# A change to a kernel

A Trainium2 kernel in raw Bass. Each change is traced through the code before it is run; then its result is given, and at the end why.

## The inputs

From the reference program:

~~~python
kernel_name = 'mk_decoder_preln_d2_seqx_r8_7fb845'
~~~

The reference program's inputs, by name, type and shape:

~~~text
x: float32 [64, 64, 256]
ctx_2048: float32 [64, 64, 256]
L0_attn_mu_r: float32 [256]
L0_attn_mu_k: float32 [256]
L0_attn_mu_v: float32 [256]
L0_attn_wkv_w: float32 [256]
L0_attn_wkv_u: float32 [256]
L0_attn_Wr: float32 [256, 256]
L0_attn_Wk: float32 [256, 256]
L0_attn_Wv: float32 [256, 256]
L0_attn_Wo: float32 [256, 256]
L0_xattn_w_in: float32 [192, 64]
L0_xattn_b_in: float32 [192]
L0_xattn_w_out: float32 [64, 64]
L0_xattn_b_out: float32 [64]
L0_xattn_w_ct: float32 [64, 64]
L0_xattn_b_ct: float32 [64]
L0_ffn_w_gate_up: float32 [2048, 256]
L0_ffn_w_proj: float32 [256, 1024]
L1_attn_Wq: float32 [256, 256]
L1_attn_bq: float32 [256]
L1_attn_Wk: float32 [256, 256]
L1_attn_bk: float32 [256]
L1_attn_Wv: float32 [256, 256]
L1_attn_bv: float32 [256]
L1_attn_Wo: float32 [256, 256]
L1_attn_bo: float32 [256]
L1_ffn_Wr: float32 [256, 8]
L1_ffn_Wg: float32 [8, 256, 256]
L1_ffn_Wu: float32 [8, 256, 256]
L1_ffn_Wd: float32 [8, 256, 256]
~~~

## The kernel

This version passes the check below. Parts that the changes do not touch are left out, as marked.

~~~python
from contextlib import ExitStack
import numpy as np
import concourse.bass as bass
from concourse import mybir
F32 = mybir.dt.float32
BF16 = mybir.dt.bfloat16
ALU = mybir.AluOpType
ACT = mybir.ActivationFunctionType
AX = mybir.AxisListType
P = 128
SEQS, T, D = 64, 64, 256
PAIRS = SEQS * T // P
NT = D // P
S2 = P // T
HW = 8
HD = T // HW
NH = 16
# ... lines 18 to 21 left out
GROUP = 64
E8 = 8
PARTS_R = 2
REGION = SEQS * T // PARTS_R
BLOCKS = 2 * REGION // P + E8 - 1
EPS_LN = 1e-5
EPS_F32 = float(np.finfo(np.float32).eps)
# ... lines 29 to 34 left out
C_EPS = C_LOWER + E8 * E8
C_MHALF = C_EPS + 1
C_ONE = C_MHALF + 1
C_BEFORE = C_ONE + 1
C_ONES = C_BEFORE + P
C_UPTO = C_ONES + P
# ... lines 41 to 48 stand in the diff
    c[:, C_ID:C_ID + P] = np.eye(P)
    for h in range(8):
        c[row // DH == h, C_H16 + h] = DH ** -0.5
    for mt in range(NT):
        i = mt * P + row[:, None]
        j = mt * BAND + np.arange(WIN)[None, :]
        c[:, C_BAND + mt * WIN:C_BAND + (mt + 1) * WIN] = np.where(abs(i - j) <= BAND, 0.0, -BIG)
    c[:, C_CAUSAL:C_CAUSAL + T] = np.where(np.arange(T)[None, :] <= row[:, None] % T, 0.0, -BIG)
    i, j = np.divmod(np.arange(E8 * E8), E8)
    c[:, C_LOWER:C_LOWER + E8 * E8] = (j < i).astype(np.float32)[None, :]
    c[:, C_EPS] = EPS_LN
    c[:, C_MHALF] = -0.5
    c[:, C_ONE] = 1.0
    c[:, C_BEFORE:C_BEFORE + P] = np.triu(np.ones((P, P)), 1)
    c[:, C_ONES:C_ONES + P] = 1.0
# ... lines 64 to 71 stand in the diff
def wait(eng, sem, value):
    if isinstance(value, int) and value <= 0:
        return
    eng.wait_ge(sem, value)
def over(eng, n, step):
    step(0, 0, True, False)
# ... lines 78 to 83 left out
def by_parity(i, u, each=16):
    return ((i - u) * (each // 2)) + each if not isinstance(i, int) else (i // 2 + 1) * each
def broadcast_row(dram, offset, n):
    return bass.AP(dram.tensor, offset, [[0, P], [1, n]])
def by_tile(to, vector):
    return [(to[:, t:t + 1], vector[t * P:(t + 1) * P].rearrange("(p a) -> p a", a=1)) for t in range(NT)]
class Core:
    def __init__(self, nc, ctx):
# ... lines 92 to 95 left out
        self.c = self.sb("const_sb", [P, C_ALL])
        self.ps = ctx.enter_context(nc.psum_tensor("ps", [P, 8, 512], F32))
# ... lines 98 to 100 left out
    def sb(self, name, shape, dt=F32, ctx=None):
        return (ctx or self.ctx).enter_context(self.nc.sbuf_tensor(name, shape, dt))
    def sem(self, name):
        self.sems.append(self.nc.alloc_semaphore(name=name))
        return self.sems[-1]
# ... lines 106 to 110 left out
def normalise(nc, v, core, out, p, width=1):
    last = None
    for w in range(width):
        last = nc.vector.tensor_scalar(out[:, w, :] if width > 1 else out,
                                       core.x[:, p + w, :], core.stat[:, p + w, 0:1],
                                       core.stat[:, p + w, 1:2], ALU.subtract, ALU.mult)
    return last
class Finish:
    def __init__(self, core, name, ctx):
        self.core = core
# ... lines 121 to 124 left out
        self.made = core.sem(f"{name}_made")
        self.rstd = core.sem(f"{name}_rstd")
    def statistics(self, nc, v, p, u):
        v.wait_ge(self.made, nth(p, 3, 1))
        nc.vector.bn_stats(self.bst[:], self.xnew[u][:]).then_inc(self.made, 1)
        v.wait_ge(self.made, nth(p, 3, 2))
        nc.vector.tensor_scalar(self.core.x[:, p, :], self.xnew[u][:], 1.0, None, ALU.mult)
        nc.vector.bn_aggr(self.agg[:], self.bst[:]).then_inc(self.made, 1)
    def reciprocal_std(self, nc, g, p):
        g.wait_ge(self.made, nth(p, 3, 3))
# ... lines 135 to 141 left out
def begin_loads(core, name, loads):
    landed = core.nc.alloc_semaphore(name=name)
    with core.nc.Block() as block:
        @block.sync
        def _(sp):
            for to, of in loads:
                sp.dma_start(to, of).then_inc(landed, 16)
    return landed, 16 * len(loads)
def load_x(core, x_dram, const_dram, first, others, zeros, tiles):
    nc = core.nc
    parts, each = 4, PAIRS // 4
    with ExitStack() as ctx:
        bst = core.sb("load_bst", [P, PAIRS, 6], ctx=ctx)
        var = core.sb("load_var", [P, PAIRS], ctx=ctx)
        landed = [core.sem(f"load_x{i}") for i in range(parts)]
        consts, cleared = core.sem("load_constants"), core.sem("load_cleared")
# ... lines 158 to 160 left out
        rows = x_dram.rearrange("(n s) t d -> (s t) n d", s=S2)
# ... lines 162 to 164 left out
        with nc.Block() as block:
            @block.sync
            def _(sp):
                sp.dma_start(core.c[:], const_dram).then_inc(consts, 16)
                for to, of in first:
                    sp.dma_start(to, of).then_inc(weights[0], 16)
# ... lines 171 to 180 left out
            def _(a):
                for i in range(parts):
                    a.dma_start(core.x[:, i * each:(i + 1) * each, :],
                                rows[:, i * each:(i + 1) * each, :]).then_inc(landed[i], 16)
                for i in range(1, len(tiles), 2):
                    a.wait_ge(turned, i + 1)
                    to, of = copy_tile(i)
                    nc.scalar.activation(to, of, ACT.Copy).then_inc(copied[1], 1)
            @block.vector
            def _(v):
                for z in zeros:
                    nc.vector.memset(z, 0.0).then_inc(cleared, 1)
                for p in range(PAIRS):
                    if p % each == 0:
                        v.wait_ge(landed[p // each], 16)
# ... lines 196 to 203 left out
            def _(g):
                g.wait_ge(cleared, len(zeros))
                for to, of in others:
                    g.dma_start(to, of).then_inc(weights[1], 16)
# ... lines 208 to 214 left out
def wide_attention(core, name, ctx_dram, w=None):
    nc, c, ps = core.nc, core.c, core.ps
    banded = w is not None
    NHS = S2 * HW
# ... lines 219 to 226 left out
    ROWS = 6
    PARTS = 3
    R_MAX = 96
    MX = HW * NT
    with ExitStack() as ctx:
        def sb(n, shape, dt=F32):
            return core.sb(f"{name}_{n}", shape, dt, ctx=ctx)
        def sem(n):
            return core.sem(f"{name}_{n}")
        def per_buffer(n):
            return [[sem(f"{n}{u}{s}") for s in range(S2)] for u in range(2)]
# ... lines 238 to 240 left out
        parts = sb("parts", [P, 2, PARTS, D], BF16)
        rest = sb("rest", [P, 2, D])
        scratch = [core.nc.dram_tensor(f"{name}_rows{u}", (2, P, ROWS, D), BF16).ap() for u in range(2)]
        qp = [[sb(f"qp{u}{s}", [P, HW, D], BF16) for s in range(S2)] for u in range(2)]
        kp = [[sb(f"kp{u}{s}", [P, HW, D], BF16) for s in range(S2)] for u in range(2)]
# ... lines 246 to 255 left out
        on = sb("on", [P, D])
# ... lines 257 to 280 left out
        with nc.Block() as block:
            @block.sync
            def _(sp):
                def load_context(p, u):
                    if banded:
                        wait(sp, gated, 2 * (p - 1))
                        to = enc[u][:]
                    else:
                        wait(sp, v_made, p - 1)
                        to = qk[u][:, 1, :]
                    sp.dma_start(to, ctx_dram.rearrange("(n s) t d -> n (s t) d", s=S2)[p]).then_inc(landed[u], 16)
                def store(p, u):
                    sp.wait_ge(left_over, 2 * (p + 1))
                    at = 0
                    for part, n in Q_ROWS:
                        src = parts[:, 0, part, :].rearrange("p (a d) -> p a d", a=1).broadcast_to([P, n, D])
                        sp.dma_start(scratch[u][0, :, at:at + n, :], src).then_inc(stored[u], 16)
                        at += n
                    at = 0
                    for n in K_ROWS:
                        sp.dma_start(scratch[u][1, :, at:at + n, :], parts[:, 1, 0:n, :]).then_inc(stored[u], 16)
                        at += n
                def place(p, u, s):
                    if s == 0:
                        sp.wait_ge(stored[u], by_parity(p, u, 96))
                    else:
                        wait(sp, scores_t, idx(p - 2, HW * (s + 1)))
                    for m, to in enumerate((qp, kp)):
                        for a in range(QUADS // 2):
                            src = scratch[u][m].rearrange("(g h d) r x -> h (d r) g x", g=QUAD, h=QUADS)[s * QUADS // 2 + a]
                            sp.dma_start(to[u][s][0:ROWS * HD, a * QUAD:(a + 1) * QUAD, :], src).then_inc(placed[u][s], 16)
                def place_maxima(p, u, s):
                    sp.wait_ge(max_kept, run(p, s) + 1)
                    for part in range(PARTS):
                        row = qp[u][s][R_MAX + part:R_MAX + part + 1, :, :].rearrange("a h (m n) -> a (h m) n", n=P)
                        sp.dma_start(row, mrow[s][part * MX:(part + 1) * MX, :]).then_inc(rows_in[u][s], 16)
# ... lines 317 to 332 left out
                sp.wait_ge(preset, 1)
# ... lines 334 to 708 left out
def gated_mlp(core, name, chunks, gate_w, up_w, down_w, router=None, out_dram=None, landed=None):
    nc, c, ps = core.nc, core.c, core.ps
    moe = router is not None
    C = chunks
    BANK_G, BANK_D, BANK_X, BANK_L = 0, 2, 4, 5
    TURN, EVAC, ROUTE = (2, 3, 4) if moe else (0, 0, 2)
    with ExitStack() as ctx:
        def sb(n, shape, dt=F32):
            return core.sb(f"{name}_{n}", shape, dt, ctx=ctx)
        def sem(n):
            return core.sem(f"{name}_{n}")
# ... lines 720 to 726 left out
        if moe:
# ... lines 728 to 734 left out
            logits, routed, route_exp, added = sem("logits"), sem("routed"), sem("route_exp"), sem("added")
            left = [sem(f"out_left{u}") for u in range(2)]
            ROUTED = 12
        else:
            parts = [sb(f"parts{u}", [P, 3, NT, P], BF16) for u in range(2)]
# ... lines 740 to 744 left out
            squared, summed, ms_made, inv_made = sem("squared"), sem("summed"), sem("ms"), sem("inv")
# ... lines 746 to 749 left out
        with nc.Block() as block:
            @block.tensor
            def _(pe):
# ... lines 753 to 758 left out
                def gate_up(p, u, j):
# ... lines 760 to 763 left out
                    rows = [xt[u][:, kt, :] for kt in range(NT)] if moe else [parts[u][:, n, kt, :] for n in range(3) for kt in range(NT)]
# ... lines 765 to 820 left out
            def _(a):
                def keep_x(p, u):
# ... lines 823 to 826 left out
                    to = xt[u if moe else 0]
# ... lines 828 to 857 left out
            def _(v):
# ... lines 859 to 868 left out
                def first_rest(p, u):
                    v.wait_ge(x_ready, p + 1)
                    wait(v, left_over, 2 * p)
                    nc.vector.tensor_tensor(rest[:], xt[0][:], parts[u][:, 0, :, :], ALU.subtract).then_inc(left_over, 1)
                def last_part(p, u):
                    v.wait_ge(rounded, p + 1)
                    nc.vector.tensor_tensor(parts[u][:, 2, :, :], rest[:], parts[u][:, 1, :, :], ALU.subtract).then_inc(left_over, 1)
                def add_expert(p, u, j):
                    v.wait_ge(downed, idx(p, j) + 1)
                    if j == 0:
                        v.wait_ge(routed, nth(p, ROUTED, ROUTED))
                        wait(v, left[u], by_parity(p - 2, u) if not isinstance(p, int) or p >= 2 else 0)
                        old = core.x[:, p, :]
                    else:
                        v.wait_ge(added, idx(p, j))
                        old = acc[u][:]
                    nc.vector.scalar_tensor_tensor(out=acc[u][:], in0=ps[:, BANK_D + j % 2, 0:D], scalar=wt[u][:, j:j + 1],
                                                   in1=old, op0=ALU.mult, op1=ALU.add).then_inc(added, 1)
# ... lines 887 to 911 left out
                def mean_square(p):
                    v.wait_ge(summed, p + 1)
                    nc.vector.tensor_scalar(ms[:], ps[:, BANK_L, 0:1], 1.0 / FF, 4 * EPS_F32, ALU.mult, ALU.add).then_inc(ms_made, 1)
                def new_x(p, u):
                    v.wait_ge(inv_made, p + 1)
                    v.wait_ge(downed, idx(p, C))
                    nc.vector.scalar_tensor_tensor(out=fin.xnew[u][:], in0=ps[:, BANK_D + u, 0:D], scalar=inv[:],
                                                   in1=core.x[:, p, :], op0=ALU.mult, op1=ALU.add).then_inc(fin.made, 1)
# ... lines 920 to 964 left out
            if moe:
                @block.sync
                def _(sp):
                    def step(p, u, first, last):
                        sp.wait_ge(added, idx(p, C))
                        sp.dma_start(out_dram.rearrange("(n s) t d -> n (s t) d", s=S2)[p], acc[u][:]).then_inc(left[u], 16)
                    over(sp, PAIRS, step)
                    for u in range(2):
                        sp.wait_ge(left[u], 16 * (PAIRS // 2))
            else:
                @block.gpsimd
                def _(g):
                    def step(p, u, first, last):
                        for j in range(C):
# ... lines 979 to 982 left out
                            if j == 0:
                                wait(g, summed, p)
# ... lines 985 to 995 left out
WIDE = 1024
TERNARY_SETS = 2 * FF // P * D // WIDE + NT * FF // WIDE
def load_ternary(core, ctx, w_gu, w_proj):
    nat = core.sb("tern_rows", [P, TERNARY_SETS, WIDE], ctx=ctx)
    loads, gu_sets = [], TERNARY_SETS - NT
    for i in range(TERNARY_SETS):
        if i < gu_sets:
            rows = WIDE // D
            src = w_gu.rearrange("(r p) d -> p r d", p=P)[:, i * rows:(i + 1) * rows, :]
# ... lines 1005 to 1008 left out
def ternary_weights(core, ctx, nat, landed):
    nc, ps = core.nc, core.ps
# ... lines 1011 to 1015 left out
    with ExitStack() as stage:
        sb = lambda n, shape, dt=F32: core.sb(f"tern_{n}", shape, dt, ctx=stage)
        half = sb("half", [P, sets, wide], BF16)
        quant = sb("quant", [P, sets, wide], BF16)
        total, thr, nthr = (sb(n, [P, wide // GROUP]) for n in ("total", "thr", "nthr"))
        scale = sb("scale", [P, wide // GROUP], BF16)
        up, dn, q = (sb(n, [P, wide], BF16) for n in ("up", "dn", "q"))
# ... lines 1023 to 1025 left out
        halved, steps, added, turned, copied, id_made = (
            core.sem(f"tern_{n}") for n in ("halved", "steps", "added", "turned", "copied", "ident"))
        tiles = []
        for r in range(gu_rows):
            for kt in range(NT):
                at = r * D + kt * P
                tiles.append((gu_t[:, kt, r * P:(r + 1) * P], at // wide, at % wide))
# ... lines 1033 to 1038 left out
        with nc.Block() as block:
            @block.vector
            def _(v):
                nc.vector.tensor_copy(ident[:], core.ident).then_inc(id_made, 1)
                for i in range(sets):
                    done = lambda k: v.wait_ge(steps, nth(i, PER, k))
                    v.wait_ge(halved, i + 1)
                    nc.vector.tensor_reduce(total[:], groups(half[:, i, :]), AX.X, ALU.add, apply_absolute_value=True).then_inc(steps, 1)
                    done(1)
                    nc.vector.tensor_scalar(scale[:], total[:], 1.0 / GROUP, floor, ALU.mult, ALU.max).then_inc(steps, 1)
# ... lines 1049 to 1057 left out
                    wait(v, added, 2 * (i - 1))
                    nc.vector.tensor_tensor(groups(wh[i % 2][:]), groups(q[:]), spread(scale[:]), ALU.mult).then_inc(steps, 1)
            @block.gpsimd
            def _(g):
                for i in range(sets):
                    g.wait_ge(steps, nth(i, PER, PER))
                    wait(g, added, 2 * i)
                    nc.gpsimd.tensor_tensor(diff[:], wh[i % 2][:], half[:, i, :], ALU.subtract).then_inc(added, 1)
                    g.wait_ge(added, 2 * i + 1)
                    nc.gpsimd.tensor_tensor(quant[:, i, :], half[:, i, :], diff[:], ALU.add).then_inc(added, 1)
            @block.tensor
            def _(pe):
                pe.wait_ge(id_made, 1)
                for n, (_, i, at) in enumerate(tiles):
                    pe.wait_ge(added, 2 * (i + 1))
                    wait(pe, copied, n - 7)
                    nc.tensor.transpose(ps[:, n % 8, 0:P // 2].bitcast(BF16), quant[:, i, at:at + P], ident[:]).then_inc(turned, 1)
# ... lines 1075 to 1090 left out
            loads.append((gu[:, t, :, m * D:(m + 1) * D], of[:, t * P:(t + 1) * P, :].rearrange("e k f -> k e f")))
        loads.append((down[:, t, :, :], wd[:, t * P:(t + 1) * P, :].rearrange("e k f -> k e f")))
    return (router, gu, down), loads
ROWS = BLOCKS * P
ROW = D + 2
CLEAR = 13
# ... lines 1097 to 1131 stand in the diff
    TURNED = {i + 1: [PP + i] for i in range(PP)}
    LOGITS = {i + 2: [PP + i] for i in range(PP)}
    FULL = {(k + 1) * G + 1: PER + k for k in range(PER)}
    EXPS = {n + 1: g for n, g in FULL.items()}
    RANKS = {n + 2: g for n, g in FULL.items()}
    PLACES = {n + 3: g for n, g in FULL.items()}
# ... lines 1138 to 1143 stand in the diff
        def sem(n):
            return core.sem(f"{name}_{n}")
        row = [sb(f"row{k}", [P, PAIRS, ROW]) for k in range(2)]
        xt = [sb(f"xt{u}", [P, NT, P]) for u in range(2)]
        z, ex, prob, rank, chosen, wts, t1, t2 = (
            sb(n, [P, G, E8]) for n in ("z", "ex", "prob", "rank", "chosen", "wts", "t1", "t2"))
        sel, first, second = (sb(n, [P, GROUPS, G, E8]) for n in ("sel", "first", "second"))
        s1, s2 = (sb(n, [P, PP, E8]) for n in ("s1", "s2"))
        start = [sb(f"start{k}", [P, PP]) for k in range(2)]
# ... lines 1153 to 1155 left out
        at = [sb(f"at{k}", [P, PAIRS], I32) for k in range(2)]
        tokens, over_start, n_blocks, upto, ends = (
            sb("tokens", [P, E8]), sb("over_start", [P, E8, REGION // P]), sb("n_blocks", [P, E8]),
            sb("upto", [P, E8, E8]), sb("ends", [P, E8]))
        begin = sb("begin", [P, E8])
        past, expert_f, expert_c = sb("past", [P, BLOCKS, E8]), sb("expert_f", [P, BLOCKS]), sb("expert_c", [P, BLOCKS])
        expert = [sb(f"expert{h}", [P, BLOCKS], I32) for h in range(PARTS_R)]
        xb = [sb(f"xb{r}", [P, ROW]) for r in range(RB)]
        to = [sb(f"to{r}", [P, 1], I32) for r in range(RB)]
        xbt = [sb(f"xbt{u}", [P, NT, P]) for u in range(2)]
        th = [sb(f"tanh{u}", [P, D]) for u in range(2)]
# ... lines 1167 to 1173 stand in the diff
        counted, tabled = sem("counted"), sem("tabled")
        scattered = [sem(f"scattered{h}") for h in range(PARTS_R)]
# ... lines 1176 to 1185 stand in the diff
                order.append(("block", n + 3))
            order += [("pair", p) for p in TURNED.get(n, [])]
        turn = {what: k for k, what in enumerate(order)}
        kept_before = {}
        for k, (what, i) in enumerate(order):
            kept_before[k] = (sum(w == "pair" for w, _ in order[:k]), sum(w == "block" for w, _ in order[:k]))
# ... lines 1192 to 1197 left out
                    pe.wait_ge(xb_kept, blocks)
        with nc.Block() as block:
            @block.sync
            def _(sp):
                def load_block(n):
# ... lines 1203 to 1226 stand in the diff
                    k = turn["pair", p]
                    pe.wait_ge(normed, p + 1)
                    bank_free(pe, k)
                    for kt in range(NT):
                        mm = nc.tensor.transpose(ps[:, BANK_X + k % 2, kt * P:(kt + 1) * P], row[0][:, p, kt * P:(kt + 1) * P], core.ident)
# ... lines 1232 to 1255 left out
                def count(part):
                    last = (part + 1) * PER - 1
                    pe.wait_ge(routed, ROUTED * (last + 1))
                    n = 0
                    for q in range(part * PER, last + 1):
                        for i in range(G):
                            n += 1
                            mm = nc.tensor.matmul(ps[:, BANK_P, 0:E8], c[:, C_ONES:C_ONES + P], sel[:, q, i, :], start=(n == 1), stop=(n == PP))
                    mm.then_inc(counted, 1)
                def turn_block(n):
                    k = turn["block", n]
                    pe.wait_ge(xb_in[n % RB], 16 * (n // RB + 1))
                    bank_free(pe, k)
                    for kt in range(NT):
                        mm = nc.tensor.transpose(ps[:, BANK_X + k % 2, kt * P:(kt + 1) * P], xb[n % RB][:, kt * P:(kt + 1) * P], core.ident)
                    mm.then_inc(turned, 1)
                def gate_up(n):
# ... lines 1273 to 1275 left out
                    for kt in range(NT):
                        mm = nc.tensor.matmul(ps[:, BANK_G + n % 2, :], xbt[n % 2][:, kt, :], gu[:, kt, bass.ds(e, 1), :].rearrange("p a f -> p (a f)"),
# ... lines 1278 to 1286 left out
                def down_product(n, e):
                    pe.wait_ge(h_kept, n + 1)
                    wait(pe, y_kept, n)
                    for ft in range(NT):
                        mm = nc.tensor.matmul(ps[:, BANK_D, 0:D], ht[n % 2][:, ft, :], down[:, ft, bass.ds(e, 1), :].rearrange("p a f -> p (a f)"),
                                              start=(ft == 0), stop=(ft == NT - 1))
                    mm.then_inc(downed, 1)
                def expert_of(n):
                    part, b = of(n)
                    if b == 0:
                        pe.wait_ge(tabled, TABLE * part + 9)
                    return pe.value_load(expert[part][0:1, b:b + 1], min_val=0, max_val=E8 - 1)
                turn_x(0)
                pe.wait_ge(*landed)
                for p in range(PP):
                    if p + 1 < PP:
# ... lines 1303 to 1328 left out
            def _(a):
                def copy_row(p):
                    a.wait_ge(normed, p + 1)
                    nc.scalar.activation(row[1][:, p, 0:D], row[0][:, p, 0:D], ACT.Copy).then_inc(copied, 1)
# ... lines 1333 to 1353 left out
                for p in range(PP):
# ... lines 1355 to 1374 left out
            def _(v):
                tt = nc.vector.tensor_tensor
                wide = lambda t: t[:].rearrange("p (i a) -> p i a", a=1).broadcast_to([P, G, E8])
                rows = lambda bank: ps[:, bank, 0:G * E8].rearrange("p (i e) -> p i e", e=E8)
                table8 = lambda at_: c[:, at_:at_ + E8 * E8].rearrange("p (i j) -> p i j", i=E8)
                def normalise_x(p):
                    normalise(nc, v, core, row[0][:, p, 0:D], p).then_inc(normed, 1)
                def less_maximum(g):
                    did = lambda k: v.wait_ge(routed, ROUTED * g + k)
                    v.wait_ge(logits, G * (g + 1))
                    nc.vector.tensor_reduce(lmax[:], rows(BANK_L), AX.X, ALU.max).then_inc(routed, 1)
                    did(1)
                    tt(z[:], rows(BANK_L), wide(lmax), ALU.subtract).then_inc(routed, 1)
                def ranks(g):
# ... lines 1389 to 1394 left out
                    tt(prob[:], ex[:], wide(rsum), ALU.mult).then_inc(routed, 1)
# ... lines 1396 to 1399 left out
                    tt(beats[:], of_j, of_i, ALU.is_gt).then_inc(routed, 1)
                    tt(ties[:], of_j, of_i, ALU.is_equal).then_inc(routed, 1)
                    did(7)
                    tt(ties[:], ties[:], lower, ALU.mult).then_inc(routed, 1)
                    did(8)
                    tt(beats[:], beats[:], ties[:], ALU.add).then_inc(routed, 1)
# ... lines 1406 to 1411 left out
                    tt(chosen[:], prob[:], sel[:, g, :, :], ALU.mult).then_inc(routed, 1)
                def choices(g):
# ... lines 1414 to 1419 left out
                    tt(second[:, g, :, :], sel[:, g, :, :], first[:, g, :, :], ALU.subtract).then_inc(routed, 1)
                    did(15)
                    tt(wts[:], chosen[:], wide(rcsum), ALU.mult).then_inc(routed, 1)
                    did(17)
                    tt(t1[:], wts[:], first[:, g, :, :], ALU.mult).then_inc(routed, 1)
                    tt(t2[:], wts[:], second[:, g, :, :], ALU.mult).then_inc(routed, 1)
                    did(18)
                    nc.vector.tensor_reduce(row[0][:, mine, D + 1], t1[:], AX.X, ALU.add).then_inc(routed, 1)
                    did(19)
                    nc.vector.tensor_reduce(row[1][:, mine, D + 1], t2[:], AX.X, ALU.add).then_inc(routed, 1)
                    v.wait_ge(placed, g + 1)
                    did(20)
                    tt(t1[:], rows(BANK_P), first[:, g, :, :], ALU.mult).then_inc(routed, 1)
                    did(21)
                    tt(t2[:], rows(BANK_P), second[:, g, :, :], ALU.mult).then_inc(routed, 1)
# ... lines 1435 to 1438 left out
                def block_table(part):
                    did = lambda k: v.wait_ge(tabled, TABLE * part + k)
                    starts = c[:, C_STARTS:C_STARTS + REGION // P].rearrange("p (a i) -> p a i", a=1).broadcast_to([P, E8, REGION // P])
                    number = c[:, C_BLOCK:C_BLOCK + BLOCKS]
                    of_part = lambda t: t[:, part * PER:(part + 1) * PER, :, :].rearrange("p q i e -> p (q i) e")
                    mine = slice(part * PP, (part + 1) * PP)
                    v.wait_ge(counted, part + 1)
                    nc.vector.tensor_copy(tokens[:], ps[:, BANK_P, 0:E8]).then_inc(tabled, 1)
                    did(1)
                    tt(over_start[:], tokens[:].rearrange("p (e a) -> p e a", a=1).broadcast_to([P, E8, REGION // P]), starts, ALU.is_gt).then_inc(tabled, 1)
# ... lines 1449 to 1451 left out
                    tt(upto[:], table8(C_UPTO), n_blocks[:].rearrange("p (a e) -> p a e", a=1).broadcast_to([P, E8, E8]), ALU.mult).then_inc(tabled, 1)
# ... lines 1453 to 1455 left out
                    tt(past[:], number.rearrange("p (b a) -> p b a", a=1).broadcast_to([P, BLOCKS, E8]),
                       ends[:].rearrange("p (a e) -> p a e", a=1).broadcast_to([P, BLOCKS, E8]), ALU.is_ge).then_inc(tabled, 1)
# ... lines 1458 to 1462 left out
                    nc.vector.tensor_copy(expert[part][:], expert_c[:]).then_inc(tabled, 1)
                    tt(begin[:], ends[:], n_blocks[:], ALU.subtract).then_inc(tabled, 1)
                    did(10)
                    by_pair = begin[:].rearrange("p (a e) -> p a e", a=1).broadcast_to([P, PP, E8])
                    tt(s1[:], of_part(first), by_pair, ALU.mult).then_inc(tabled, 1)
                    tt(s2[:], of_part(second), by_pair, ALU.mult).then_inc(tabled, 1)
# ... lines 1469 to 1477 left out
                    nc.vector.tensor_copy(at[0][:, mine], start[0][:]).then_inc(tabled, 1)
                    did(16)
                    nc.vector.tensor_copy(at[1][:, mine], start[1][:]).then_inc(tabled, 1)
                def make_hidden(n):
                    v.wait_ge(tanhed, n + 1)
                    wait(v, h_turned, n - 1)
                    nc.vector.scalar_tensor_tensor(out=tg[n % 2][:], in0=th[n % 2][:], scalar=1.0, in1=ps[:, BANK_G + n % 2, 0:D],
                                                   op0=ALU.add, op1=ALU.mult).then_inc(hidden, 1)
                    v.wait_ge(hidden, 2 * n + 1)
# ... lines 1487 to 1497 stand in the diff
                for g in range(PER):
                    less_maximum(g)
                    ranks(g)
                    choices(g)
                block_table(0)
                make_hidden(0)
                for n in range(N):
# ... lines 1505 to 1510 left out
                    if n in EXPS:
                        less_maximum(EXPS[n])
                    if n in RANKS:
                        ranks(RANKS[n])
                    if n in CHOICES:
# ... lines 1516 to 1522 stand in the diff
                    g.wait_ge(copied, p + 1)
# ... lines 1524 to 1547 stand in the diff
                        for p in range(PP + 2 * (n - MOVED), PP + 2 * (n - MOVED) + 2):
                            scatter(p)
def time_mixing(core, name, weights, mu, decay, bonus):
    nc, ps = core.nc, core.ps
    wr, wk, wv, wo = weights
    UNITS = PAIRS // 2
    Q = 2 * S2
    R = NT * Q
    L = T + 1
    NEG = -1e38
    BANK_X, BANK_R, BANK_K, BANK_V, BANK_O = 0, 1, 2, 3, 4
# ... lines 1559 to 1563 left out
    with ExitStack() as ctx:
        def sb(n, shape, dt=F32):
            return core.sb(f"{name}_{n}", shape, dt, ctx=ctx)
        def sem(n):
            return core.sem(f"{name}_{n}")
# ... lines 1569 to 1587 left out
        out_mm, made, rstd = sem("out_mm"), sem("made"), sem("rstd")
        now = lambda t: t[:, :, 1:L]
        before = lambda t: t[:, :, 0:T]
        flat = lambda t: t[:].rearrange("p r l -> p (r l)")
        rows = lambda bank: ps[:, bank, :].rearrange("p (r t) -> p r t", t=T)
        def there(q):
            return not (isinstance(q, int) and q >= UNITS)
        with nc.Block() as block:
            @block.tensor
            def _(pe):
# ... lines 1598 to 1615 left out
                def output(q, u):
                    pe.wait_ge(sums, nth(q, SUMS, 8))
                    wait(pe, made, nth(q - 1, 4, 1))
# ... lines 1619 to 1634 left out
            def _(a):
                def keep_x(q, u):
                    a.wait_ge(x_turned, q + 1)
                    nc.scalar.activation(now(xt[u]), rows(BANK_X), ACT.Copy).then_inc(x_ready, 1)
                def keep_products(q, u):
                    a.wait_ge(projected, q + 1)
                    wait(a, diffs, nth(q - 2, DIFFS, 4))
                    nc.scalar.activation(now(kp[u]), rows(BANK_K), ACT.Copy).then_inc(kept, 1)
                    wait(a, share, nth(q - 2, SHARE, 1))
                    nc.scalar.activation(vk[u][:], rows(BANK_V), ACT.Copy).then_inc(kept, 1)
                    wait(a, sums, nth(q - 2, SUMS, 6))
                    nc.scalar.activation(er[u][:], rows(BANK_R), ACT.Exp, scale=-1.0).then_inc(kept, 1)
# ... lines 1647 to 1678 left out
            def _(v):
                def tt(out, x0, x1, op):
                    return nc.vector.tensor_tensor(out, x0, x1, op)
                def mix(q, u):
                    v.wait_ge(x_ready, q + 1)
                    tt(dx[:], now(xt[u]), before(xt[u]), ALU.subtract).then_inc(mixed, 1)
# ... lines 1685 to 1703 left out
                def recurrence(q, u):
# ... lines 1705 to 1707 left out
                    tt(now(ev), now(e2b), vk[u][:], ALU.mult).then_inc(sums, 1)
# ... lines 1709 to 1714 left out
                    tt(n1[:], e1[:], before(aa), ALU.mult).then_inc(sums, 1)
                    did(4)
                    v.wait_ge(share, nth(q, SHARE, 1))
                    tt(num[:], n1[:], n2[:], ALU.add).then_inc(sums, 1)
                def ratio(q, u):
# ... lines 1720 to 1726 left out
                    tt(y[u][:], flat(num), flat(rd), ALU.mult).then_inc(sums, 1)
                def new_x(q, u):
                    did = lambda k: v.wait_ge(made, nth(q, 4, k))
                    v.wait_ge(out_mm, q + 1)
                    tt(xnew[u][:], ps[:, BANK_O, :].rearrange("p (w d) -> p w d", w=2), core.x[:, bass.ds(2 * q, 2), :], ALU.add).then_inc(made, 1)
# ... lines 1732 to 1734 left out
                    ins.then_inc(made, 1)
# ... lines 1736 to 1739 left out
                    ins.then_inc(made, 1)
                def keep(q):
                    v.wait_ge(rstd, nth(q, 2, 2))
                    nc.vector.tensor_scalar(core.stat[:, bass.ds(2 * q, 2), 0:1], agg[:, :, 0:1], 1.0, None, ALU.mult)
                    nc.vector.tensor_scalar(core.stat[:, bass.ds(2 * q, 2), 1:2], rs[:, :, 1:2], 1.0, None, ALU.mult).then_inc(made, 1)
# ... lines 1745 to 1783 left out
            def _(g):
                def tt(out, x0, x1, op):
                    return nc.gpsimd.tensor_tensor(out, x0, x1, op)
                def differences(q, u):
                    g.wait_ge(maxima, 2 * q + 1)
                    wait(g, exps, nth(q - 1, EXPS, 1))
                    tt(a1[:], before(top), now(top), ALU.subtract).then_inc(diffs, 1)
                    wait(g, exps, nth(q - 1, EXPS, 2))
                    tt(a2[:], now(kp[u]), now(top), ALU.subtract).then_inc(diffs, 1)
                    g.wait_ge(maxima, 2 * q + 2)
                    wait(g, exps, nth(q - 1, EXPS, 3))
                    tt(b1[:], before(top), pm[:], ALU.subtract).then_inc(diffs, 1)
                    wait(g, exps, nth(q - 1, EXPS, 4))
                    tt(b2[:], now(kp[u]), pm[:], ALU.subtract).then_inc(diffs, 1)
                def pool_share(q, u):
                    g.wait_ge(exps, nth(q, EXPS, 4))
                    wait(g, sums, nth(q - 1, SUMS, 5))
                    tt(n2[:], e2[:], vk[u][:], ALU.mult).then_inc(share, 1)
                    g.wait_ge(sums, nth(q, SUMS, 3))
                    tt(d1[:], e1[:], before(bb), ALU.mult).then_inc(share, 1)
                    g.wait_ge(share, nth(q, SHARE, 2))
                    tt(den[:], d1[:], e2[:], ALU.add).then_inc(share, 1)
                def reciprocal_std(q):
                    g.wait_ge(made, nth(q, 4, 3))
# ... lines 1808 to 1819 left out
def causal_attention(core, name, weights, b_q, b_k, b_v, b_o):
    nc, c, ps = core.nc, core.c, core.ps
# ... lines 1822 to 1824 left out
    BANK_X, BANK_QK, BANK_V, BANK_S, BANK_T, BANK_O = 0, 1, 2, 3, 5, 7
    SM = 5
    with ExitStack() as ctx:
        def sb(n, shape, dt=F32):
            return core.sb(f"{name}_{n}", shape, dt, ctx=ctx)
        def sem(n):
            return core.sem(f"{name}_{n}")
# ... lines 1832 to 1839 left out
        top, total, rtotal = (sb(n, [P, NH]) for n in ("top", "total", "rtotal"))
        prt = sb("prt", [P, HP, P])
        on = sb("on", [P, D])
# ... lines 1843 to 2073 left out
def decoder(nc, i, out):
    with ExitStack() as ctx:
        core = Core(nc, ctx)
# ... lines 2077 to 2091 left out
        with ExitStack() as stage:
            regions, cleared = clear_regions(core, stage)
# ... lines 2094 to 2096 left out
        with ExitStack() as own:
            rows, loads = load_ternary(core, own, i['L0_ffn_w_gate_up'], i['L0_ffn_w_proj'])
# ... lines 2099 to 2125 left out
~~~

## The check

Each version is built for the chip and then run in the instruction-level simulator with its race detector on. The run must end, and the outputs must be finite and agree with the reference within bounds. A version can fail by a data race, a semaphore race, a deadlock, NaN or inf, wrong values, a read of memory that it has not written, or a refusal by the build. The simulator fills memory that was never written with NaN and refuses most reads of bytes that still belong to an earlier tile.

## Change 1, to the kernel above

~~~diff
--- before.py
+++ after.py
@@ -41,8 +41,8 @@
 C_STARTS = C_UPTO + 64
 C_BLOCK = C_STARTS + REGION // P
 C_SPARE = C_BLOCK + BLOCKS
-C_TOKEN = C_SPARE + 13
-C_ALL = C_TOKEN + PAIRS // PARTS_R
+C_TOKEN = C_SPARE + BLOCKS
+C_ALL = C_TOKEN + 2 * (PAIRS // PARTS_R)
 def constant_table():
     c = np.zeros((P, C_ALL), np.float32)
     row = np.arange(P)
@@ -64,8 +64,11 @@
     c[:, C_UPTO:C_UPTO + E8 * E8] = (j <= i).astype(np.float32)[None, :]
     c[:, C_STARTS:C_STARTS + REGION // P] = np.arange(REGION // P) * P
     c[:, C_BLOCK:C_BLOCK + BLOCKS] = np.arange(BLOCKS)
-    c[:, C_SPARE:C_SPARE + CLEAR] = REGION + (row[:, None] * CLEAR + np.arange(CLEAR)[None, :]) % P
-    c[:, C_TOKEN:C_TOKEN + PAIRS // PARTS_R] = row[:, None] + P * np.arange(PAIRS // PARTS_R)[None, :]
+    q, a = np.divmod(np.arange(BLOCKS), CLEAR)
+    c[:, C_SPARE:C_SPARE + BLOCKS] = 2 * REGION + (q * P + row[:, None]) * CLEAR + a
+    pp = PAIRS // PARTS_R
+    for k in range(2):
+        c[:, C_TOKEN + k * pp:C_TOKEN + (k + 1) * pp] = k * REGION + row[:, None] * pp + np.arange(pp)[None, :]
     return c
 def nth(run, per, k):
     return run * per + k
@@ -1097,35 +1100,38 @@
 def clear_regions(core, ctx):
     nc = core.nc
     x_in = [nc.dram_tensor(f"moe_rows_in{h}", (ROWS, ROW), F32).ap() for h in range(PARTS_R)]
-    total = [nc.dram_tensor(f"moe_total{h}", (REGION + P, D), F32).ap() for h in range(PARTS_R)]
+    y_out = [nc.dram_tensor(f"moe_rows_out{h}", (2 * REGION + ROWS, D), F32).ap() for h in range(PARTS_R)]
     zero = core.sb("region_zero", [P, CLEAR, ROW], ctx=ctx)
     made, cleared = nc.alloc_semaphore(name="region_zero_made"), nc.alloc_semaphore(name="region_cleared")
+    parts = ROWS // (P * CLEAR)
     with nc.Block() as block:
         @block.gpsimd
         def _(g):
             nc.gpsimd.memset(zero[:].rearrange("p a d -> p (a d)"), 0.0).then_inc(made, 1)
             g.wait_ge(made, 1)
-            nc.gpsimd.tensor_copy(zero[:, :, D:D + 1], core.c[:, C_SPARE:C_SPARE + CLEAR].rearrange("p (a b) -> p a b", b=1)).then_inc(made, 1)
+            for q in range(parts):
+                wait(g, cleared, 16 * PARTS_R * q)
+                spare = core.c[:, C_SPARE + q * CLEAR:C_SPARE + (q + 1) * CLEAR]
+                nc.gpsimd.tensor_copy(zero[:, :, D:D + 1], spare.rearrange("p (a b) -> p a b", b=1)).then_inc(made, 1)
         @block.sync
         def _(sp):
-            sp.wait_ge(made, 2)
-            for h in range(PARTS_R):
-                for at in range(0, ROWS, P * CLEAR):
-                    to = x_in[h][at:at + P * CLEAR, :].rearrange("(p a) d -> p a d", a=CLEAR)
+            for q in range(parts):
+                sp.wait_ge(made, q + 2)
+                for h in range(PARTS_R):
+                    to = x_in[h][q * P * CLEAR:(q + 1) * P * CLEAR, :].rearrange("(p a) d -> p a d", a=CLEAR)
                     sp.dma_start(to, zero[:]).then_inc(cleared, 16)
-                sp.dma_start(total[h][REGION:REGION + P, :], zero[:, 0, 0:D]).then_inc(cleared, 16)
-    return (x_in, total), (cleared, 16 * PARTS_R * (ROWS // (P * CLEAR) + 1))
+    return (x_in, y_out), (cleared, 16 * PARTS_R * parts)
 def routed_experts(core, name, experts, regions, out_dram, landed):
     nc, c, ps = core.nc, core.c, core.ps
     router, gu, down = experts
-    x_in, total = regions
+    x_in, y_out = regions
     PP = PAIRS // PARTS_R
     G = 8
     GROUPS = PAIRS // G
     PER = PP // G
     N = PARTS_R * BLOCKS
     BANK_G, BANK_X, BANK_H, BANK_D, BANK_L, BANK_P = 0, 2, 4, 5, 6, 7
-    RB = 6
+    RB = 5
     ROUTED, TABLE = 25, 18
     I32 = mybir.dt.int32
     NORMED = {i: [PP + i] for i in range(PP)}
@@ -1138,6 +1144,9 @@
     CHOICES = {n + 4: g for n, g in FULL.items()}
     COUNT = max(CHOICES) + 1
     MOVED = COUNT + 2
+    QUARTERS = 4
+    EACH = PP // QUARTERS
+    SUMMED = {BLOCKS + 14 + i: i for i in range(PP)}
     with ExitStack() as ctx:
         def sb(n, shape, dt=F32):
             return core.sb(f"{name}_{n}", shape, dt, ctx=ctx)
@@ -1167,7 +1176,7 @@
         tg = [sb(f"tg{u}", [P, D]) for u in range(2)]
         h = [sb(f"h{u}", [P, D]) for u in range(2)]
         ht = [sb(f"ht{u}", [P, NT, P]) for u in range(2)]
-        yb = [sb(f"yb{r}", [P, D]) for r in range(4)]
+        yb = [sb(f"yb{r}", [P, D]) for r in range(RB)]
         numbered, normed, copied, x_kept, logits = (sem(n) for n in ("numbered", "normed", "copied", "x_kept", "logits"))
         turned, xb_kept = sem("turned"), sem("xb_kept")
         routed, route_exp, placed = sem("routed"), sem("route_exp"), sem("placed")
@@ -1176,10 +1185,13 @@
         xb_in = [sem(f"xb_in{r}") for r in range(RB)]
         gu_made, tanhed, hidden = (sem(n) for n in ("gate_up", "tanh", "hidden"))
         h_turned, h_kept, downed, y_kept = (sem(n) for n in ("h_turned", "h_kept", "down", "y_kept"))
-        begun = [sem(f"total_begun{h}") for h in range(PARTS_R)]
-        to_made, added, left = sem("to_made"), sem("added"), sem("out_left")
+        sent = [sem(f"y_sent{r}") for r in range(RB)]
+        y_in = [[sem(f"y_in{h}_{q}") for q in range(QUARTERS)] for h in range(PARTS_R)]
+        to_made, summed, left = sem("to_made"), sem("summed"), sem("out_left")
         def of(n):
             return divmod(n, BLOCKS)
+        def uses(n, r):
+            return (n - r + RB - 1) // RB
         order = [("pair", p) for p in range(PP)] + [("block", n) for n in range(3)]
         for n in range(N):
             if n + 3 < N:
@@ -1203,24 +1215,30 @@
                     part, b = of(n)
                     if b == 0:
                         sp.wait_ge(scattered[part], 2 * 16 * PP)
-                    wait(sp, added, 16 * (n - RB + 1))
+                    wait(sp, sent[n % RB], 16 * (n // RB))
                     sp.dma_start(xb[n % RB][:], x_in[part][b * P:(b + 1) * P, :]).then_inc(xb_in[n % RB], 16)
-                def store_out(part):
-                    sp.wait_ge(added, 16 * BLOCKS * (part + 1))
-                    rows = out_dram.rearrange("n t d -> (n t) d")
-                    for q in range(4):
-                        each = REGION // 4
-                        sp.dma_start(rows[part * REGION + q * each:part * REGION + (q + 1) * each, :].rearrange("(a b) d -> a (b d)", b=4),
-                                     total[part][q * each:(q + 1) * each, :].rearrange("(a b) d -> a (b d)", b=4)).then_inc(left, 16)
-                for part in range(PARTS_R):
-                    sp.dma_start(total[part][0:REGION, :].rearrange("(n q) d -> q n d", q=P),
-                                 core.x[:, part * PP:(part + 1) * PP, :]).then_inc(begun[part], 16)
+                def load_outputs(part):
+                    for r in range(RB):
+                        sp.wait_ge(sent[r], 16 * uses((part + 1) * BLOCKS, r))
+                    for q in range(QUARTERS):
+                        for k in range(2):
+                            of_plane = y_out[part][k * REGION:(k + 1) * REGION, :].rearrange("(p i) d -> p i d", p=P)
+                            sp.dma_start(row[k][:, part * PP + q * EACH:part * PP + (q + 1) * EACH, 0:D],
+                                         of_plane[:, q * EACH:(q + 1) * EACH, :]).then_inc(y_in[part][q], 16)
+                def store_out(part, q):
+                    at = part * PP + q * EACH
+                    sp.wait_ge(summed, 2 * (at + EACH))
+                    sp.dma_start(out_dram.rearrange("(n s) t d -> (s t) n d", s=S2)[:, at:at + EACH, :], core.x[:, at:at + EACH, :]).then_inc(left, 16)
                 for n in range(N):
                     load_block(n)
-                    if n == BLOCKS + RB:
-                        store_out(0)
-                store_out(1)
-                sp.wait_ge(left, 16 * 4 * PARTS_R)
+                    if n == BLOCKS + 5:
+                        load_outputs(0)
+                    if n - 6 in SUMMED and SUMMED[n - 6] % EACH == EACH - 1:
+                        store_out(0, SUMMED[n - 6] // EACH)
+                load_outputs(1)
+                for q in range(QUARTERS):
+                    store_out(1, q)
+                sp.wait_ge(left, 16 * QUARTERS * PARTS_R)
             @block.tensor
             def _(pe):
                 def turn_x(p):
@@ -1487,11 +1505,18 @@
                     tt(h[n % 2][:], tg[n % 2][:], ps[:, BANK_G + n % 2, D:2 * D], ALU.mult).then_inc(hidden, 1)
                 def keep_y(n):
                     v.wait_ge(downed, n + 1)
-                    wait(v, added, 16 * (n - 3))
-                    nc.vector.tensor_scalar(yb[n % 4][:], ps[:, BANK_D, 0:D], xb[n % RB][:, D + 1:D + 2], None, ALU.mult).then_inc(y_kept, 1)
-                ids = c[:, C_TOKEN:C_TOKEN + PP].rearrange("p (n a) -> p n a", a=1)
+                    wait(v, sent[n % RB], 16 * (n // RB))
+                    nc.vector.tensor_scalar(yb[n % RB][:], ps[:, BANK_D, 0:D], xb[n % RB][:, D + 1:D + 2], None, ALU.mult).then_inc(y_kept, 1)
+                def add_up(p):
+                    part, i = divmod(p, PP)
+                    if i % EACH == 0:
+                        v.wait_ge(y_in[part][i // EACH], 32)
+                    tt(core.x[:, p, :], core.x[:, p, :], row[0][:, p, 0:D], ALU.add).then_inc(summed, 1)
+                    v.wait_ge(summed, 2 * p + 1)
+                    tt(core.x[:, p, :], core.x[:, p, :], row[1][:, p, 0:D], ALU.add).then_inc(summed, 1)
                 for part in range(PARTS_R):
                     for k in range(2):
+                        ids = c[:, C_TOKEN + k * PP:C_TOKEN + (k + 1) * PP].rearrange("p (n a) -> p n a", a=1)
                         nc.vector.tensor_copy(row[k][:, part * PP:(part + 1) * PP, D:D + 1], ids).then_inc(numbered, 1)
                 for p in range(PP):
                     normalise_x(p)
@@ -1516,7 +1541,11 @@
                         choices(CHOICES[n])
                     if n == COUNT + 1:
                         block_table(1)
+                    if n in SUMMED:
+                        add_up(SUMMED[n])
                 keep_y(N - 1)
+                for p in range(PP, PAIRS):
+                    add_up(p)
             @block.gpsimd
             def _(g):
                 def scatter(p):
@@ -1524,24 +1553,21 @@
                     for k in range(2):
                         g.indirect_dma_start(x_in[p // PP], bass.IndirectOffsetOnAxis(ap=at[k][:, p:p + 1], axis=0), row[k][:, p, :], None,
                                              ).then_inc(scattered[p // PP], 16)
-                def add(n):
+                def send(n):
                     part, b = of(n)
                     g.wait_ge(xb_in[n % RB], 16 * (n // RB + 1))
-                    wait(g, added, 16 * (n - RB + 1))
+                    wait(g, sent[n % RB], 16 * (n // RB))
                     nc.gpsimd.tensor_copy(to[n % RB][:], xb[n % RB][:, D:D + 1]).then_inc(to_made, 1)
-                    if b == 0:
-                        g.wait_ge(begun[part], 16)
                     g.wait_ge(to_made, n + 1)
                     g.wait_ge(y_kept, n + 1)
-                    wait(g, added, 16 * n)
-                    g.indirect_dma_start(total[part], bass.IndirectOffsetOnAxis(ap=to[n % RB][:, 0:1], axis=0), yb[n % 4][:], None,
-                                         compute_op=ALU.add).then_inc(added, 16)
+                    g.indirect_dma_start(y_out[part], bass.IndirectOffsetOnAxis(ap=to[n % RB][:, 0:1], axis=0), yb[n % RB][:], None,
+                                         ).then_inc(sent[n % RB], 16)
                 g.wait_ge(numbered, 2 * PARTS_R)
                 g.wait_ge(tabled, TABLE)
                 for p in range(PP):
                     scatter(p)
                 for n in range(N):
-                    add(n)
+                    send(n)
                     if n == MOVED:
                         g.wait_ge(tabled, 2 * TABLE)
                     if MOVED <= n < MOVED + PP // 2:
~~~

### Trace

1. The diff, hunk by hunk.
 - Constants: C_SPARE widens from 13 to BLOCKS columns, and C_TOKEN from 16 to 32.
 - `constant_table`: new spare ids and two planes of token ids.
 - `clear_regions`: `total` becomes `y_out` with 2*REGION+ROWS rows, and the clear is done in `parts` rounds with the id column rewritten each round.
 - `routed_experts`: RB goes from 6 to 5, and QUARTERS, EACH and SUMMED are new. `yb` goes from 4 to 5 slots. Semaphores `begun` and `added` go; `sent`, `y_in` and `summed` come.
 - SP: `load_block` waits on `sent`, `load_outputs` writes `row[k]`, and `store_out` reads `core.x`.
 - Vector: `keep_y` waits on `sent`, and `add_up` is new. GpSimd: `send` is a plain scatter with no serial wait.

2. Numbers. PAIRS=32, REGION=2048, BLOCKS=(4096/128)+7=39, ROWS=4992, PP=16, N=78, `parts`=4992/1664=3. FULL={9:2, 17:3}, CHOICES={13:2, 21:3}, COUNT=22, MOVED=24, SUMMED={53:0 ... 68:15}, EACH=4.

3. Are the ids in range and unique? The spare id is `2 * REGION + (q * P + row) * CLEAR + a`. The row of `x_in` it lands in is q*1664+row*13+a, so id = 4096 + that row, from 4096 to 9087. `y_out` has 4096+4992=9088 rows, so the last one fits. Token ids are k*2048+row*16+i, covering 0..4095 once each. All are exact in fp32 and survive the copy to int32. No index repeats within one scatter, which is the condition the Trainium skill's DMA page puts on indirect scatters. `np.divmod(np.arange(39), 13)` broadcasts to (128, 39), matching the slice.

4. Can the clear rewrite `zero` under a DMA? GpSimd memset makes `made` 1, and copy 0 makes it 2. SP waits `q + 2` = 2 and issues two DMAs (`cleared` reaches 32). Round 1: GpSimd waits 32, copies, `made`=3; SP waits 3. Round 2: GpSimd waits 64, then `made`=4. Only two DMAs are ever in flight at those waits and each threshold is their full total, so partial counts cannot meet it. The final count 96 equals 16*2*3. The returned value follows, and there is no cycle, since GpSimd waits only for SP's previous round and SP only for GpSimd's copy of the same round.

5. Slot reuse with RB=5. `load_block(n)` waits `sent[n % RB]` at 16*(n//5): n=5 waits 16 on slot 0, n=44 waits 128 on slot 4, n=77 waits 240 on slot 2. Those are the sends of n-5. `send(n-5)` follows `to_made` and `y_kept`, and `y_kept` follows the down product and hence the turn of that `xb`. So the transposes, the `D + 1` scalar read and the id copy all precede the overwrite. `yb[n % RB]` and `to[n % RB]` are guarded by the same count. One semaphore per slot has one DMA in flight, so no later completion can fill an earlier wait.

6. Does one slot less close a cycle? The order places block n+3 at trip n, so its load needs send n-2. That needs `keep_y(n-2)`, and the closing `keep_y(N - 1)` suggests one block of lag: `keep_y(n-2)` in vector trip n-1. The exact lines of the PE and vector loops are left out. On the printed lines, send n-2 needs only products of trips before n, so no cycle shows. The GpSimd stop after `send(24)` waits 2*TABLE, made in vector trip 23; that needs no block whose slot waits for send 25.

7. Does `load_outputs` wait for every write it reads? `uses(39, r)`: r=0 gives 43//5=8 (0..35), r=3 gives 40//5=8 (3..38), r=4 gives 39//5=7 (4..34). `uses(78, r)`: r=0 gives 16, r=2 gives 16 (2..77), r=3 gives 15 (3..73). These are the numbers of sends per slot, each a full multiple of 16. Sends are serialised per slot, so the count proves that all of them landed. Part 1's sends go to another DRAM tensor. Both planes are fully written, as each token's two rows carry ids k*2048+row*16+i. The reading view `(p i) d -> p i d` takes p*16+i into `row[k][p, part*16+i]`, which matches.

8. Two sends may now be in flight into one `y_out`. The removed `wait(g, added, 16 * n)` protected an accumulate's read-modify-write. The new DMA is a plain write, and rows are disjoint across blocks because every `x_in` row carries its own id. The `x_in` scatters already run unordered in the same form, with disjoint destinations.

9. Does `load_outputs` overwrite `row[k]` while someone still reads? Columns 0:D of pairs 0..15 are read by `turn_x`, `copy_row` and the scatters. SP waited `scattered[0]` at 2*16*16=512 before block 0. The scatters wait `copied` and `tabled`, and `tabled` rests on the routing, which rests on the transposes. For part 1, `scattered[1]` was waited at block 39. Columns D and D+1 are not written. The later NORMED trips write pairs 16..31 only, in trips 0..15. This suspicion has a complete chain against it.

10. `add_up`. At p=0 (trip 53) vector waits `y_in[0][0]` at 32, two DMAs of 16 each. SP issues these after `load_block(44)`, which needs send 39; the sends they wait for end at 38, so trip 53 cannot block them. The second add waits `summed` 2p+1, closing the same-engine read after write. Two SBUF inputs start at partition 0. Every earlier reader of `core.x` in this phase is vector itself in `normalise`, finished by then; the `begun` DMA that read it is gone, and so is its wait.

11. `store_out(0, q)` fires at n=62, 66, 70, 74, waiting `summed` 8, 16, 24, 32. The first needs `add_up(3)` in trip 56, while load 62 already waited for send 57. The last needs `add_up(15)` in trip 68, before load 74's send 69. For part 1 the waits are 40..64, and 64 = 2*32. The output view is that of `load_x`, so pair n and partition (s t) match. `left` ends at 16*4*2=128 from eight stores.

12. Finite values: padding rows have zero data and weight, so `yb` is zero and goes to spare rows nobody reads. Space: constants +168 B, `yb` +1024, `xb` -1032, `to` one slot less. That is about 156 B per partition net, and the total cannot be formed from the printed lines. The semaphore count rises by about ten in this phase; whether earlier ones are freed is left out.

13. Weighing. No printed access lacks an order, and no count misses its constant. The riskiest new access is the DMA into `row[k]`, closed by `sp.wait_ge(scattered[part], 2 * 16 * PP)` for old readers and by the `uses` waits for its source. Small growth in space and semaphores, plus the unseen loop order around RB=5, leave some doubt. The forecast is that the version passes.

Verdict before the run: it passes the check (chance of passing: 86 in 100).

### Result

The version passed the check.

## Why change 1 passed

A near version failed with a data race:

~~~text
RaceCondition: Single-core race (core 0)
WRITE(moe_rows_out0) without proper synchronization with prior op WRITE(moe_rows_out0) that updates moe_y_sent0 to 128, but this WRITE only waited on moe_y_sent0 >= 112 since its last clear or decrement (128 increments before that are not counted). Both are SDMA packets (numbered per (queue, engine) ring, over the whole run, in the order their producers registered them): prior is packet #119 on SWDGE queue 0 (qPoolDynamic) engine 8; current is packet #120 on SWDGE queue 0 (qPoolDynamic) engine 8: same ring (engine 8), but no packet from #119 up to (not including) #120 carries DMB or WB, and a  [cut]
[cut]
~~~

From that version to this one (the hunks that bear on the fault; 2 others are left out):

~~~diff
--- before.py
+++ after.py
@@ -42,5 +42,5 @@
 C_BLOCK = C_STARTS + REGION // P
 C_SPARE = C_BLOCK + BLOCKS
-C_TOKEN = C_SPARE + 13
+C_TOKEN = C_SPARE + BLOCKS
 C_ALL = C_TOKEN + 2 * (PAIRS // PARTS_R)
 def constant_table():
@@ -65,5 +65,6 @@
     c[:, C_STARTS:C_STARTS + REGION // P] = np.arange(REGION // P) * P
     c[:, C_BLOCK:C_BLOCK + BLOCKS] = np.arange(BLOCKS)
-    c[:, C_SPARE:C_SPARE + CLEAR] = 2 * REGION + (row[:, None] * CLEAR + np.arange(CLEAR)[None, :]) % P
+    q, a = np.divmod(np.arange(BLOCKS), CLEAR)
+    c[:, C_SPARE:C_SPARE + BLOCKS] = 2 * REGION + (q * P + row[:, None]) * CLEAR + a
     pp = PAIRS // PARTS_R
     for k in range(2):
@@ -1100,7 +1101,8 @@
     nc = core.nc
     x_in = [nc.dram_tensor(f"moe_rows_in{h}", (ROWS, ROW), F32).ap() for h in range(PARTS_R)]
-    y_out = [nc.dram_tensor(f"moe_rows_out{h}", (2 * REGION + P, D), F32).ap() for h in range(PARTS_R)]
+    y_out = [nc.dram_tensor(f"moe_rows_out{h}", (2 * REGION + ROWS, D), F32).ap() for h in range(PARTS_R)]
     zero = core.sb("region_zero", [P, CLEAR, ROW], ctx=ctx)
     made, cleared = nc.alloc_semaphore(name="region_zero_made"), nc.alloc_semaphore(name="region_cleared")
+    parts = ROWS // (P * CLEAR)
     with nc.Block() as block:
         @block.gpsimd
@@ -1108,13 +1110,16 @@
             nc.gpsimd.memset(zero[:].rearrange("p a d -> p (a d)"), 0.0).then_inc(made, 1)
             g.wait_ge(made, 1)
-            nc.gpsimd.tensor_copy(zero[:, :, D:D + 1], core.c[:, C_SPARE:C_SPARE + CLEAR].rearrange("p (a b) -> p a b", b=1)).then_inc(made, 1)
+            for q in range(parts):
+                wait(g, cleared, 16 * PARTS_R * q)
+                spare = core.c[:, C_SPARE + q * CLEAR:C_SPARE + (q + 1) * CLEAR]
+                nc.gpsimd.tensor_copy(zero[:, :, D:D + 1], spare.rearrange("p (a b) -> p a b", b=1)).then_inc(made, 1)
         @block.sync
         def _(sp):
-            sp.wait_ge(made, 2)
-            for h in range(PARTS_R):
-                for at in range(0, ROWS, P * CLEAR):
-                    to = x_in[h][at:at + P * CLEAR, :].rearrange("(p a) d -> p a d", a=CLEAR)
+            for q in range(parts):
+                sp.wait_ge(made, q + 2)
+                for h in range(PARTS_R):
+                    to = x_in[h][q * P * CLEAR:(q + 1) * P * CLEAR, :].rearrange("(p a) d -> p a d", a=CLEAR)
                     sp.dma_start(to, zero[:]).then_inc(cleared, 16)
-    return (x_in, y_out), (cleared, 16 * PARTS_R * (ROWS // (P * CLEAR)))
+    return (x_in, y_out), (cleared, 16 * PARTS_R * parts)
 def routed_experts(core, name, experts, regions, out_dram, landed):
     nc, c, ps = core.nc, core.c, core.ps
~~~

The riskiest change is dropping `wait(g, added, 16 * n)`. Sends from different slots can now be in flight into one `y_out`, so their rows must be disjoint. The Trainium skill's DMA page says that nothing orders DMAs across the engines and that the full completion count is the order available.

What keeps it right is `2 * REGION + (q * P + row[:, None]) * CLEAR + a`. Every cleared row of `x_in` gets its own spare id, 4096 to 9087. `y_out` has 9088 rows, and the clear loop rewrites the id column for each of its three rounds. Token ids fill 0 to 4095 once.

The near version kept `% P`. Its padding rows all went to 128 spare rows, and every 128-row block holds each residue once, so two padded blocks wrote the same rows. Its message fits. The prior write to `moe_rows_out0` brings `moe_y_sent0` to 128, which is the eighth use of slot 0, `send(35)`. The current write had waited only for 112. It is likely one of the following part 0 sends, from another slot, though the message does not name it. The old accumulating kernel also shared spare rows, but `wait(g, added, 16 * n)` serialised its adds.

The rule, of two DMA writes of the same bytes the first must be known complete before the second is issued, comes from the message and that page.

On a chip. No chip run of this version is shown, and a pass in the simulator leaves that open.

The trace in hindsight. The forecast was right. Steps 3 and 8 decided it: unique ids up to 9087 in 9088 rows, and removal of the serial wait made harmless by disjoint destinations. Recounted: `uses` gives 8, 8 and 7 for slots 0, 3 and 4 at 39; the stores fall at 62, 66, 70 and 74; `left` ends at 128; net growth is 156 B and ten semaphores.

Step 6 rested on left-out loop lines for the one-block lag, and step 11's ordering of `add_up` against `keep_y` leans on the same lag. The pass settles the doubts of step 12 on space and semaphores, and the deadlock doubt around RB=5, for the build and the simulator.

To carry over. When a change drops the wait that serialised indirect scatters into one DRAM tensor, check that destination ids are unique across all scatters that can be in flight, padding rows included, and that the tensor is long enough for the largest id.
